# A change to a kernel

A Trainium2 kernel in raw Bass. Each change is traced through the code before it is run; then its result is given, and at the end why.

## The inputs

The reference program's inputs, by name, type and shape:

~~~text
L0_attn_hidden_states: float32 [8, 512, 128]
L0_attn_Wq: float32 [128, 1024]
L0_attn_Wk: float32 [128, 1024]
L0_attn_Wv: float32 [128, 1024]
L0_attn_Wo: float32 [1024, 128]
L0_attn_rel_bias: float32 [32, 16]
L0_ffn_Wg: float32 [8, 128]
L0_ffn_W1: float32 [8, 352, 128]
L0_ffn_W2: float32 [8, 352, 128]
L0_ffn_W3: float32 [8, 128, 352]
L0_c: float32 [8, 128]
L0_wmod: float32 [128, 768]
~~~

## The kernel

This version passes the check below. Parts that the changes do not touch are left out, as marked.

~~~python
from contextlib import ExitStack
import numpy as np
import concourse.bass as bass
from concourse import mybir
F32 = mybir.dt.float32
F32R = mybir.dt.float32r
BF16 = mybir.dt.bfloat16
ALU = mybir.AluOpType
ACT = mybir.ActivationFunctionType
P = 128
B, S, D = 8, 512, 128
H, DK = 16, 64
NP = H // 2
NT = S // P
NBUCKET, MAX_DIST = 32, 128
SAT = 91
BANDW = P + 2 * (SAT - 1)
T1W = S + (NT - 1) * P
NE, HF = 8, 352
EPS = 1e-5
HCH = [(0, 128), (128, 128), (256, 96)]
def bucket(rp):
# ... lines 23 to 47 left out
NLINE = N1 + N2
def raw(ap):
    return ap.bitcast(F32)
def band(kt):
    lo = max(0, kt * P - (SAT - 1))
    hi = min(S, kt * P + P + SAT - 1)
    return lo, hi, lo - (kt * P - (SAT - 1))
def build(nc, x, wq, wk, wv, wo, rel_bias, wg, w1, w2, w3, cT, wmod, onehot, pick, ident, flip,
          out):
    x1_dram = nc.dram_tensor("x1_dram", [B, S, D], F32, kind="Internal").ap()
    line_dram = nc.dram_tensor("line_dram", [H, NLINE], F32, kind="Internal").ap()
    line_bf_dram = nc.dram_tensor("line_bf_dram", [H, N1], BF16, kind="Internal").ap()
    far_dram = nc.dram_tensor("far_dram", [H, 2 * NT, S], F32, kind="Internal").ap()
    with ExitStack() as whole:
        def keep(name, shape, dt=F32):
            return whole.enter_context(nc.sbuf_tensor(name, shape, dt))
        g_attn = keep("g_attn", [P, B, D])
        g_ffn = keep("g_ffn", [P, B, D])
        modT = keep("modT", [P, 6, B])
        stats2 = keep("stats2", [P, B * NT, 6])
        eye = keep("eye", [P, P])
        ps = whole.enter_context(nc.psum_tensor("ps", [P, 8, 512], F32))
# ... lines 70 to 72 left out
def attention(nc, ps, x, wq, wk, wv, wo, rel_bias, cT, wmod, onehot, pick, ident, flip,
              x1_dram, line_dram, line_bf_dram, far_dram, g_attn, g_ffn, modT, stats2, eye):
    with ExitStack() as ctx:
        def sb(name, shape, dt=F32):
            return ctx.enter_context(nc.sbuf_tensor(name, shape, dt))
        def sem(name):
            return ctx.enter_context(nc.semaphore(name))
# ... lines 80 to 88 left out
        h_hi = sb("h_hi", [P, S], F32R)
        h_lo = sb("h_lo", [P, S], F32R)
        h_tmp = sb("h_tmp", [P, S])
# ... lines 92 to 108 left out
        xn = sb("xn", [P, NT, D])
# ... lines 110 to 112 left out
        rstd = sb("rstd", [P, B * NT])
        nmr = sb("nmr", [P, B * NT])
# ... lines 115 to 131 left out
        in_x = sem("in_x"); in_w = sem("in_w"); in_s = sem("in_s"); in_wo = sem("in_wo")
# ... lines 133 to 139 left out
        LINES_BF, FAR_DONE, C_REP, CLEARED = 1, 2, 3, 7
        counted = []
        def stream_sem(name, per_batch):
            s = sem(name)
            counted.append((s, per_batch))
            return s
        x_landed = stream_sem("x_landed", 16)
        xn_ready = stream_sem("xn_ready", 1)
        xt_done = stream_sem("xt_done", 1)
# ... lines 149 to 169 left out
        p_ready = stream_sem("p_ready", 4 * NP)
# ... lines 171 to 185 left out
        ST, MX = ps[:, 0:4, :], ps[:, 4:6, :]
        PV, MISC = ps[:, 6, :], ps[:, 7, :]
        MROWS = DK + NT
        def rows(h):
            return slice(DK * h, DK * h + DK)
        def others(h):
            return slice(DK * (1 - h), DK * (1 - h) + DK)
        def at(b, per_batch, c):
            return (b + 1) * per_batch + c
        FIRST, ROUND, LAST = range(0, 2), [(0, p) for p in range(2, NP)] + [(1, 0), (1, 1)], range(2, NP)
        with nc.Block() as block:
            lowered_lines = [(a, min(a + 512, NLINE + NT * S)) for a in range(0, NLINE + NT * S, 512)]
            NL = len(lowered_lines)
# ... lines 199 to 236 left out
            def _(pool):
                for s, n in counted:
                    pool.sem_inc(s, n)
                nc.gpsimd.memset(minus_ones[:, :], -1.0).then_inc(p_pool, 1)
                nc.gpsimd.memset(row_max[:, :, :], 0.0)
                for i in range(3):
                    nc.gpsimd.memset(small[:, 5 + i, :], EPS if i == 0 else 0.0).then_inc(p_pool, 1)
# ... lines 244 to 246 left out
                def step(ins):
                    n[0] += 1
                    ins.then_inc(d_chain, 1)
                    dve.wait_ge(d_chain, n[0])
# ... lines 251 to 317 left out
            def _(pe):
                pe.wait_ge(in_s, 80)
                for i, (a, e) in enumerate(lowered_lines):
                    if i >= 8:
                        pe.wait_ge(p_act, i - 7)
                    nc.tensor.matmul(ps[0:H, i % 8, 0:e - a], bias_w, onehot_sb[:, a:e],
                                     start=True, stop=True).then_inc(p_pe, 1)
                pe.wait_ge(p_dve, C_REP)
                pe.wait_ge(p_act, NL)
                for j in range(6):
                    ins = nc.tensor.matmul(ps[:, 4, j * B:(j + 1) * B], wmod_sb[:, j * D:(j + 1) * D],
                                           small[:, 4, :], start=True, stop=True)
                ins.then_inc(p_pe, 1)
                for j in range(2):
                    gate = wmod_sb[:, (2 + 3 * j) * D:(3 + 3 * j) * D]
                    for b in range(B):
                        rep = (x_in if b < 4 else x_res)[:, b % 4, :]
                        ins = nc.tensor.matmul(ps[:, 2 * j + b // 4, (b % 4) * D:(b % 4 + 1) * D],
                                               rep, gate, start=True, stop=True)
                ins.then_inc(p_pe, 1)
                pe.wait_ge(flip_bf_ready, 1)
                pe.wait_ge(in_band, 32)
                for n in range(2 * H):
                    if n >= 2:
                        pe.wait_ge(qk_done, n - 1)
                    half = n % 2 * (T1W // 2)
                    nc.tensor.matmul(ps[:, 6 + n % 2, 0:T1W // 2], flip_bf,
                                     bias_qk[:, n // 2, half:half + T1W // 2],
                                     start=True, stop=True).then_inc(qk_flip, 1)
                pe.wait_ge(mod_read, 1)
                for h in range(H):
                    if h >= 2:
                        pe.wait_ge(kq_done, h - 1)
                    nc.tensor.matmul(ps[:, 4 + h % 2, 0:BANDW], flip_sb, bias_kq[:, h, :],
                                     start=True, stop=True).then_inc(kq_flip, 1)
            @block.scalar
            def _(act):
                for i, (a, e) in enumerate(lowered_lines):
                    act.wait_ge(p_pe, i + 1)
                    nc.scalar.activation(lines[:, a:e], ps[0:H, i % 8, 0:e - a], ACT.Copy).then_inc(p_act, 1)
                act.wait_ge(p_act, NL)
                nc.scalar.activation(far_hi, lines[:, NLINE:], ACT.Copy).then_inc(p_act, 1)
                act.wait_ge(in_s, 80)
                nc.scalar.activation(small[:, 1, :], small[:, 0, :], ACT.Exp, scale=-1.0).then_inc(p_act, 1)
                act.wait_ge(stats_ready, 1)
                act.wait_ge(p_pool, 4)
                nc.scalar.activation(nmr[:, :], mean_var[:, :, 1], ACT.Sqrt,
                                     bias=small[:, 5, 0:1]).then_inc(p_act, 1)
                act.wait_ge(in_w, 48)
                for i, hi in enumerate((wqk_h[:, 0, :], wqk_h[:, 1, :], wv_h[:, :])):
                    nc.scalar.activation(hi, w_raw[:, i * H * DK:(i + 1) * H * DK], ACT.Copy).then_inc(p_act, 1)
                for n in range(2 * H):
                    act.wait_ge(qk_flip, n + 1)
                    nc.scalar.activation(
                        bias_qk[:, n // 2, n % 2 * T1W // 2:(n % 2 + 1) * T1W // 2],
                        ps[:, 6 + n % 2, 0:T1W // 2], ACT.Copy).then_inc(qk_done, 1)
        with nc.Block() as block:
# ... lines 375 to 408 left out
                def slot(b, p):
                    place_pair(b, p + 2)
# ... lines 411 to 435 left out
            def _(pool):
                def slot(b, p, outputs=True, scores=True):
                    for h in range(2 if scores else 0):
                        n = 2 * p + h
                        pr = probs[:, p % 2, h]
                        pool.wait_ge(p_ready, at(b, 4 * NP, 4 * p + 2 * h + 2))
                        pool.wait_ge(keys_summed, at(b, H, n))
                        nc.gpsimd.tensor_tensor(
                            half_sum[:, :], pr[:, 0:2, :].rearrange("p t s -> p (t s)"),
                            pr[:, 2:4, :].rearrange("p t s -> p (t s)"), ALU.add).then_inc(half_ready, 1)
                        pool.wait_ge(half_ready, at(b, H, n + 1))
                        pool.wait_ge(sum_mm, at(b, NP, p))
                        nc.gpsimd.tensor_tensor(key_sum[:, h, :], half_sum[:, 0:S], half_sum[:, S:],
                                                ALU.add).then_inc(keys_summed, 1)
                for p in FIRST:
                    slot(0, p)
                with pool.Fori(0, B - 1) as b:
                    for nb, p in ROUND:
                        slot(b + nb, p)
                for p in LAST:
                    slot(B - 1, p)
# ... lines 457 to 459 left out
                def high_tokens(b):
                    act.wait_ge(h_tmp_ready, at(b, 1, 1))
                    act.wait_ge(kq_mm, at(b, 2 * NP, 0))
                    nc.scalar.activation(h_hi[:, :], h_tmp[:, :], ACT.Copy).then_inc(h_hi_ready, 1)
# ... lines 464 to 475 left out
                def high_queries(b, p):
                    act.wait_ge(kq_mm, at(b, 2 * NP, 2 * p + 2))
                    nc.scalar.activation(q_hi[:, :], MISC, ACT.Copy, scale=0.5).then_inc(q_hi_ready, 1)
# ... lines 479 to 541 left out
                def normalise(b):
                    dve.wait_ge(x_landed, at(b, 16, 16))
                    dve.wait_ge(xt_done, at(b, 1, 0))
                    for t in range(NT):
                        at_t = bass.ds(b * NT + t, 1)
                        ins = nc.vector.tensor_scalar(xn[:, t, :], x_in[:, t, :], rstd[:, at_t],
                                                      nmr[:, at_t], ALU.mult, ALU.add)
                    ins.then_inc(xn_ready, 1)
                def modulate(b):
                    dve.wait_ge(xt_done, at(b, 1, 1))
                    dve.wait_ge(h_lo_ready, at(b, 1, 0))
                    dve.wait_ge(h_hi_ready, at(b, 1, 0))
                    nc.vector.tensor_scalar(h_tmp[:, :], MISC, modT[:, 1, bass.ds(b, 1)],
                                            modT[:, 0, bass.ds(b, 1)], ALU.mult, ALU.add).then_inc(h_tmp_ready, 1)
                def low_tokens(b):
                    dve.wait_ge(h_hi_ready, at(b, 1, 1))
                    dve.wait_ge(kq_mm, at(b, 2 * NP, 0))
                    nc.vector.tensor_tensor(h_lo[:, :], h_tmp[:, :], h_hi[:, :].bitcast(F32),
                                            ALU.subtract).then_inc(h_lo_ready, 1)
# ... lines 561 to 675 left out
            def _(pe):
                def transpose_tokens(b):
                    pe.wait_ge(xn_ready, at(b, 1, 1))
                    pe.wait_ge(q_lo_ready, at(b, NP, 0))
                    for t in range(NT):
                        ins = nc.tensor.transpose(MISC[:, t * P:(t + 1) * P], xn[:, t, :], eye[:, :])
                    ins.then_inc(xt_done, 1)
# ... lines 683 to 700 left out
                def project_queries(b, p):
                    pe.wait_ge(k_lo_ready, at(b, NP, p + 1))
                    project(p, 1)
# ... lines 704 to 717 left out
                def maxima_scores(b, p, tiles):
                    for i in tiles:
# ... lines 720 to 727 left out
                        nc.tensor.matmul(MX[:, i % 2, :], qa[:, p % 2, h, t * P:(t + 1) * P],
                                         kab[:, p % 2, h, 0, :], start=True, stop=True).then_inc(mx_mm, 1)
                def scores_a(b, p, u):
                    h, kt0 = u // 2, 2 * (u % 2)
                    pe.wait_ge(p_ready, at(b, 4 * NP, 4 * p + u - 1))
                    for kt in (kt0, kt0 + 1):
                        nc.tensor.matmul(ST[:, kt, :], kab[:, p % 2, h, 0, kt * P:(kt + 1) * P],
                                         qa[:, p % 2, h, :], start=True, stop=False)
# ... lines 736 to 744 left out
                def scores(b, p, u):
                    scores_a(b, p, u)
                    scores_b(b, p, u)
                def weighted_values(b, p, kt):
                    if kt == 0:
                        pe.wait_ge(p_ready, at(b, 4 * NP, 4 * (p + 1)))
                        pe.wait_ge(o_ready, at(b, NP, p))
                    for h in range(2):
# ... lines 753 to 755 left out
                    if kt == NT - 1:
                        ins.then_inc(pv_mm, 1)
                def denominators(b, p, following=True):
                    pe.wait_ge(keys_summed, at(b, H, 2 * (p + 1)))
                    pe.wait_ge(q_lo_ready, at(b, NP, p + 3 if following else NP))
                    if p == 5 and following:
                        pe.wait_ge(h_tmp_ready, at(b, 1, 2))
# ... lines 763 to 768 left out
                def output_projection(b):
# ... lines 770 to 774 left out
                    ins.then_inc(wo_mm, 1)
                def slot(b, p, outputs=True, ahead=True, project=True, prior=True, following=True):
                    transpose_maxima(b, p)
                    if p == 6 and project:
# ... lines 779 to 832 left out
def experts(nc, ps, wg, w1, w2, w3, x1_dram, g_ffn, modT, stats2, eye, out):
    with ExitStack() as ctx:
        def sb(name, shape, dt=F32):
            return ctx.enter_context(nc.sbuf_tensor(name, shape, dt))
        def sem(name):
            return ctx.enter_context(nc.semaphore(name))
        NC = len(HCH)
        w12_raw = sb("w12_raw", [P, 2, NE * HF])
        w12_h = sb("w12_h", [P, 2, NE * HF], F32R)
        w12_l = sb("w12_l", [P, 2, NE * HF], F32R)
        w3_sb = sb("w3_sb", [P, NC, NE, D])
        wg_sb = sb("wg_sb", [P, NE])
        mv = sb("mv", [P, B * NT, 2])
        rstd = sb("rstd2", [P, B * NT])
        nmr = sb("nmr2", [P, B * NT])
        eps = sb("eps2", [P, 1])
        iota = sb("iota", [P, NE])
        x1 = sb("x1", [P, NT, D])
        xn = sb("xn2", [P, NT, D])
        h_hi = sb("h2_hi", [P, S], F32R)
        h_lo = sb("h2_lo", [P, S], F32R)
        h_tmp = sb("h2_tmp", [P, S])
# ... lines 855 to 858 left out
        weight = sb("weight", [P, NT, NE])
        weight2 = sb("weight2", [P, NT, NE])
        act_g = sb("act_g", [P, 2, S])
        hidden = sb("hidden", [P, 2, NC, S])
        acc = sb("acc", [P, 2, NT, D])
        y_out = sb("y_out", [P, NT, D])
        in_w = sem("f_in_w"); in_x = sem("f_in_x"); chain = sem("f_chain")
        chain_seen = sem("f_chain_seen")
        v_ready = sem("f_v_ready"); r_ready = sem("f_r_ready"); p_ready = sem("f_pool")
        wh = sem("f_wh"); wl = sem("f_wl")
        xn_ready = sem("f_xn"); xt_done = sem("f_xt"); hi_ready = sem("f_hi")
        tmp_ready = sem("f_tmp"); lo_ready = sem("f_lo"); gate_mm = sem("f_gate_mm")
        g_mm = sem("f_g_mm"); u_mm = sem("f_u_mm"); silu_ready = sem("f_silu"); hid_ready = sem("f_hid")
        y_mm = sem("f_y_mm"); y_added = sem("f_y_added"); out_ready = sem("f_out"); stored = sem("f_stored")
        NU = NE * NC
        with nc.Block() as block:
            @block.sync
            def _(sp):
                sp.dma_start(wg_sb[:, :], wg).then_inc(in_w, 16)
                for c, (r0, n) in enumerate(HCH):
                    sp.dma_start(w3_sb[0:n, c, :, :], w3[r0:r0 + n]).then_inc(in_w, 16)
                for i, w in enumerate((w1, w2)):
                    sp.dma_start(w12_raw[:, i, :], w).then_inc(in_w, 16)
                with sp.Fori(0, B) as b:
                    sp.wait_ge(out_ready, b)
                    sp.dma_start(x1[:, :, :], x1_dram[bass.ds(b, 1)].rearrange("o (t p) d -> p (o t) d", p=P)
                                 ).then_inc(in_x, 16)
                    sp.wait_ge(out_ready, b + 1)
                    sp.dma_start(out[bass.ds(b, 1)].rearrange("o (t p) d -> p (o t) d", p=P), y_out[:, :, :]
                                 ).then_inc(stored, 16)
                sp.wait_ge(stored, 16 * B)
            @block.gpsimd
            def _(pool):
                nc.gpsimd.memset(eps[:, :], EPS).then_inc(p_ready, 1)
                for e in range(NE):
                    nc.gpsimd.memset(iota[:, e:e + 1], float(e)).then_inc(p_ready, 1)
            @block.scalar
            def _(act):
                act.wait_ge(v_ready, 1)
                act.wait_ge(p_ready, 1)
                nc.scalar.activation(nmr[:, :], mv[:, :, 1], ACT.Sqrt, bias=eps[:, 0:1]).then_inc(r_ready, 1)
                act.wait_ge(in_w, 96)
                for i in range(2):
                    nc.scalar.activation(w12_h[:, i, :], w12_raw[:, i, :], ACT.Copy).then_inc(wh, 1)
                with act.Fori(0, B) as b:
                    act.wait_ge(xt_done, b + 1)
                    act.wait_ge(u_mm, b * NU)
                    nc.scalar.activation(h_hi[:, :], ps[:, 6, :], ACT.Identity, scale=modT[:, 4, bass.ds(b, 1)],
                                         bias=modT[:, 3, bass.ds(b, 1)]).then_inc(hi_ready, 1)
                    for i in range(NU):
                        n = HCH[i % NC][1]
                        act.wait_ge(g_mm, b * NU + i + 1)
                        act.wait_ge(hid_ready, b * NU + max(i - 1, 0))
                        nc.scalar.activation(act_g[0:n, i % 2, :], ps[0:n, 2 * (i % 2), :], ACT.Silu
                                             ).then_inc(silu_ready, 1)
            @block.vector
            def _(dve):
                for t in range(B * NT):
                    ins = nc.vector.bn_aggr(mv[:, t, :], stats2[:, t, :])
                ins.then_inc(v_ready, 1)
                dve.wait_ge(r_ready, 1)
                nc.vector.reciprocal(rstd[:, :], nmr[:, :]).then_inc(chain, 1)
                dve.wait_ge(chain, 1)
                nc.vector.scalar_tensor_tensor(out=nmr[:, :], in0=mv[:, :, 1], scalar=EPS, in1=rstd[:, :],
                                               op0=ALU.add, op1=ALU.mult).then_inc(chain, 1)
                dve.wait_ge(chain, 2)
                nc.vector.scalar_tensor_tensor(out=nmr[:, :], in0=nmr[:, :], scalar=-0.5, in1=rstd[:, :],
                                               op0=ALU.mult, op1=ALU.mult).then_inc(chain, 1)
                dve.wait_ge(chain, 3)
                nc.vector.scalar_tensor_tensor(out=rstd[:, :], in0=nmr[:, :], scalar=1.5, in1=rstd[:, :],
                                               op0=ALU.add, op1=ALU.mult).then_inc(chain, 1)
                dve.wait_ge(chain, 4)
                nc.vector.scalar_tensor_tensor(out=nmr[:, :], in0=mv[:, :, 0], scalar=-1.0, in1=rstd[:, :],
                                               op0=ALU.mult, op1=ALU.mult).then_inc(chain, 1)
                dve.wait_ge(chain, 5)
                for i in range(2):
                    dve.wait_ge(wh, i + 1)
                    nc.vector.tensor_tensor(w12_l[:, i, :], w12_raw[:, i, :], w12_h[:, i, :].bitcast(F32),
                                            ALU.subtract).then_inc(wl, 1)
                dve.wait_ge(p_ready, 1 + NE)
                PER = 7
                with dve.Fori(0, B) as b:
                    n = [0]
                    def step(ins):
                        n[0] += 1
                        ins.then_inc(chain, 1)
                        dve.wait_ge(chain, b * PER + 5 + n[0]).then_inc(chain_seen, 1)
                    dve.wait_ge(in_x, b * 16 + 16)
                    dve.wait_ge(xt_done, b)
                    for t in range(NT):
                        ins = nc.vector.tensor_scalar(xn[:, t, :], x1[:, t, :], rstd[:, bass.ds(b * NT + t, 1)],
                                                      nmr[:, bass.ds(b * NT + t, 1)], ALU.mult, ALU.add)
                    ins.then_inc(xn_ready, 1)
                    dve.wait_ge(xt_done, b + 1)
                    dve.wait_ge(gate_mm, b)
                    nc.vector.tensor_scalar(h_tmp[:, :], ps[:, 7, :], modT[:, 4, bass.ds(b, 1)],
                                            modT[:, 3, bass.ds(b, 1)], ALU.mult, ALU.add).then_inc(tmp_ready, 1)
                    dve.wait_ge(tmp_ready, b + 1)
                    dve.wait_ge(hi_ready, b + 1)
                    dve.wait_ge(u_mm, b * NU)
                    nc.vector.tensor_tensor(h_lo[:, :], h_tmp[:, :], h_hi[:, :].bitcast(F32),
                                            ALU.subtract).then_inc(lo_ready, 1)
                    dve.wait_ge(gate_mm, b + 1)
                    step(nc.vector.tensor_copy(score[:, :, :].rearrange("p t e -> p (t e)"), ps[:, 6, 0:NT * NE]))
# ... lines 963 to 969 left out
                    for t in range(NT):
                        for k, w in enumerate((weight, weight2)):
# ... lines 972 to 974 left out
                    step(nc.vector.tensor_tensor(weight[:, :, :], weight[:, :, :], weight2[:, :, :], ALU.add))
                    def add_expert(e):
                        dve.wait_ge(y_mm, b * NE + e + 1)
                        for t in range(NT):
                            y = ps[:, 4 + e % 2, t * D:(t + 1) * D]
                            if e == 0:
                                ins = nc.vector.tensor_scalar(acc[:, 0, t, :], y, weight[:, t, 0:1], None, ALU.mult)
                            else:
                                ins = nc.vector.scalar_tensor_tensor(
                                    out=acc[:, e % 2, t, :], in0=y, scalar=weight[:, t, e:e + 1],
                                    in1=acc[:, (e - 1) % 2, t, :], op0=ALU.mult, op1=ALU.add)
                        ins.then_inc(y_added, 1)
                        dve.wait_ge(y_added, b * NE + e + 1)
                    for i in range(NU):
                        e, c = i // NC, i % NC
                        rows = HCH[c][1]
                        dve.wait_ge(silu_ready, b * NU + i + 1)
                        dve.wait_ge(u_mm, b * NU + i + 1)
                        dve.wait_ge(y_mm, b * NE + max(e - 1, 0))
                        nc.vector.tensor_tensor(hidden[0:rows, e % 2, c, :], ps[0:rows, 2 * (i % 2) + 1, :],
                                                act_g[0:rows, i % 2, :], ALU.mult).then_inc(hid_ready, 1)
                        if c == NC - 1 and e:
                            add_expert(e - 1)
                    add_expert(NE - 1)
                    dve.wait_ge(stored, b * 16)
                    gate = g_ffn[:, bass.ds(b, 1), :].to_broadcast([P, NT, D])
                    step(nc.vector.tensor_tensor(acc[:, 0, :, :], acc[:, 1, :, :], gate, ALU.mult))
                    nc.vector.tensor_tensor(y_out[:, :, :], acc[:, 0, :, :], x1[:, :, :], ALU.add).then_inc(out_ready, 1)
            @block.tensor
            def _(pe):
                pe.wait_ge(in_w, 96)
                pe.wait_ge(wl, 2)
                with pe.Fori(0, B) as b:
                    pe.wait_ge(xn_ready, b + 1)
                    for copy in range(2):
                        for t in range(NT):
                            ins = nc.tensor.transpose(ps[:, 6 + copy, t * P:(t + 1) * P], xn[:, t, :], eye[:, :])
                    ins.then_inc(xt_done, 1)
                    pe.wait_ge(lo_ready, b + 1)
                    pe.wait_ge(hi_ready, b + 1)
                    for t in range(NT):
                        ins = nc.tensor.matmul(ps[:, 6, t * NE:(t + 1) * NE], h_tmp[:, t * P:(t + 1) * P], wg_sb[:, :],
                                               start=True, stop=True)
                    ins.then_inc(gate_mm, 1)
                    def down(e):
                        pe.wait_ge(hid_ready, b * NU + NC * (e + 1))
                        pe.wait_ge(y_added, b * NE + max(e - 1, 0))
                        for t in range(NT):
                            for c, (r0, n) in enumerate(HCH):
                                ins = nc.tensor.matmul(ps[:, 4 + e % 2, t * D:(t + 1) * D],
                                                       hidden[0:n, e % 2, c, t * P:(t + 1) * P], w3_sb[0:n, c, e, :],
                                                       start=c == 0, stop=c == NC - 1)
                        ins.then_inc(y_mm, 1)
                    for i in range(NU):
                        e, c = i // NC, i % NC
                        r0, n = HCH[c]
                        pe.wait_ge(hid_ready, b * NU + max(i - 1, 0))
                        for k, s in enumerate((g_mm, u_mm)):
                            dst = ps[0:n, 2 * (i % 2) + k, :]
                            col = slice(e * HF + r0, e * HF + r0 + n)
                            nc.tensor.matmul(dst, w12_h[:, k, col], h_hi[:, :], start=True, stop=False)
                            nc.tensor.matmul(dst, w12_h[:, k, col], h_lo[:, :], start=False, stop=False)
                            nc.tensor.matmul(dst, w12_l[:, k, col], h_hi[:, :], start=False, stop=True).then_inc(s, 1)
                        if c == 0 and e:
                            down(e - 1)
                    down(NE - 1)
def kernel(L0_attn_hidden_states, L0_attn_Wq, L0_attn_Wk, L0_attn_Wv, L0_attn_Wo, L0_attn_rel_bias,
           L0_ffn_Wg, L0_ffn_W1, L0_ffn_W2, L0_ffn_W3, L0_c, L0_wmod):
    import concourse.bacc as bacc
    from concourse.bass_utils import run_bass_kernel_spmd
    def flat(w):
        return np.ascontiguousarray(np.asarray(w).transpose(2, 0, 1).reshape(D, NE * HF))
    arrays = {
        "x": L0_attn_hidden_states, "wq": L0_attn_Wq, "wk": L0_attn_Wk, "wv": L0_attn_Wv, "wo": L0_attn_Wo,
        "rel_bias": L0_attn_rel_bias, "wg": np.asarray(L0_ffn_Wg).T,
        "w1": flat(L0_ffn_W1), "w2": flat(L0_ffn_W2), "w3": np.asarray(L0_ffn_W3).transpose(2, 0, 1),
        "cT": np.asarray(L0_c).T, "wmod": L0_wmod, **shape_constants(),
    }
    arrays = {k: np.ascontiguousarray(a) for k, a in arrays.items()}
    nc = bacc.Bacc("TRN2", target_bir_lowering=False, num_devices=1, dynamic_dma_scratch_size=1024)
    args = {k: nc.dram_tensor(k, a.shape, mybir.dt.from_np(a.dtype), kind="ExternalInput").ap()
            for k, a in arrays.items()}
    out = nc.dram_tensor("out", [B, S, D], F32, kind="ExternalOutput").ap()
    build(nc, **args, out=out)
    return run_bass_kernel_spmd(nc, [arrays], core_ids=[0]).results[0]["out"]
~~~

## The check

Each version is built for the chip and then run in the instruction-level simulator with its race detector on. The run must end, and the outputs must be finite and agree with the reference within bounds. A version can fail by a data race, a semaphore race, a deadlock, NaN or inf, wrong values, a read of memory that it has not written, or a refusal by the build. The simulator fills memory that was never written with NaN and refuses most reads of bytes that still belong to an earlier tile. The race detector takes semaphore waits and drains, with what follows from them, as order. Queue order serves between TensorE's matmuls and transposes, except in the row-tile case below; on another engine it does not order a compute instruction's write after an earlier compute instruction's read, whatever the distance. It also counts as data races, when nothing orders them, two engines on one PSUM bank and 32-partition quadrant, reads included; two matmuls from different row tiles of one tiling mode into one bank and quadrant; and two Pool instructions in which different Q7 cores both read or both write the same 16 partitions, the cores being counted from each operand's start partition. A wait on an engine's compute instruction covers its earlier compute instructions. Most reads of SBUF or PSUM bytes last written under another tensor's name are refused, padding included.

## Change 1, to the kernel above

~~~diff
--- before.py
+++ after.py
@@ -837,6 +837,9 @@
         def sem(name):
             return ctx.enter_context(nc.semaphore(name))
         NC = len(HCH)
+        NU = NE * NC
+        NSLICE = 4
+        SL = NE * HF // NSLICE
         w12_raw = sb("w12_raw", [P, 2, NE * HF])
         w12_h = sb("w12_h", [P, 2, NE * HF], F32R)
         w12_l = sb("w12_l", [P, 2, NE * HF], F32R)
@@ -847,118 +850,160 @@
         nmr = sb("nmr2", [P, B * NT])
         eps = sb("eps2", [P, 1])
         iota = sb("iota", [P, NE])
-        x1 = sb("x1", [P, NT, D])
+        x1 = sb("x1", [P, 2, NT, D])
         xn = sb("xn2", [P, NT, D])
-        h_hi = sb("h2_hi", [P, S], F32R)
-        h_lo = sb("h2_lo", [P, S], F32R)
+        h_hi = sb("h2_hi", [P, 2, S], F32R)
+        h_lo = sb("h2_lo", [P, 2, S], F32R)
         h_tmp = sb("h2_tmp", [P, S])
         score = sb("score", [P, NT, NE])
         best = sb("best", [P, NT, 8])
         best_at = sb("best_at", [P, NT, 8], mybir.dt.uint32)
         best_f = sb("best_f", [P, NT, 2])
-        weight = sb("weight", [P, NT, NE])
+        weight1 = sb("weight1", [P, NT, NE])
         weight2 = sb("weight2", [P, NT, NE])
+        weight = sb("weight", [P, 2, NT, NE])
         act_g = sb("act_g", [P, 2, S])
         hidden = sb("hidden", [P, 2, NC, S])
         acc = sb("acc", [P, 2, NT, D])
+        gated = sb("gated", [P, NT, D])
         y_out = sb("y_out", [P, NT, D])
-        in_w = sem("f_in_w"); in_x = sem("f_in_x"); chain = sem("f_chain")
+        in_w12 = [sem(f"f_in_w12_{j}") for j in range(NSLICE)]; in_w3 = sem("f_in_w3"); in_wg = sem("f_in_wg")
+        v_ready = sem("f_v_ready"); r_ready = sem("f_r_ready"); consts = sem("f_consts")
+        w_hi = sem("f_w_hi"); w_lo = sem("f_w_lo")
+        chain = sem("f_chain")
         chain_seen = sem("f_chain_seen")
-        v_ready = sem("f_v_ready"); r_ready = sem("f_r_ready"); p_ready = sem("f_pool")
-        wh = sem("f_wh"); wl = sem("f_wl")
-        xn_ready = sem("f_xn"); xt_done = sem("f_xt"); hi_ready = sem("f_hi")
-        tmp_ready = sem("f_tmp"); lo_ready = sem("f_lo"); gate_mm = sem("f_gate_mm")
-        g_mm = sem("f_g_mm"); u_mm = sem("f_u_mm"); silu_ready = sem("f_silu"); hid_ready = sem("f_hid")
-        y_mm = sem("f_y_mm"); y_added = sem("f_y_added"); out_ready = sem("f_out"); stored = sem("f_stored")
-        NU = NE * NC
+        counted = []
+        def stream_sem(name, per_batch):
+            s = sem(name)
+            counted.append((s, per_batch))
+            return s
+        x1_landed = stream_sem("f_x1_landed", 16)
+        xn_ready = stream_sem("f_xn_ready", 1)
+        xt_done = stream_sem("f_xt_done", 1)
+        tmp_ready = stream_sem("f_tmp_ready", 1)
+        hi_ready = stream_sem("f_hi_ready", 1)
+        lo_ready = stream_sem("f_lo_ready", 1)
+        gate_mm = stream_sem("f_gate_mm", 1)
+        score_read = stream_sem("f_score_read", 1)
+        g_mm = stream_sem("f_g_mm", NU)
+        u_mm = stream_sem("f_u_mm", NU)
+        silu_ready = stream_sem("f_silu_ready", NU)
+        hid_ready = stream_sem("f_hid_ready", NU)
+        y_mm = stream_sem("f_y_mm", NE)
+        y_added = stream_sem("f_y_added", NE)
+        gated_ready = stream_sem("f_gated_ready", 1)
+        out_ready = stream_sem("f_out_ready", 1)
+        stored = stream_sem("f_stored", 16)
+        def at(b, per_batch, c):
+            return (b + 1) * per_batch + c
+        X_AT, T_AT, MOD_AT, LOW_AT, GATE_AT, TOP_AT = 3, 6, 7, 9, 12, 13
+        def rounds(engine, one_round):
+            with engine.Fori(0, B // 2) as i:
+                for par in range(2):
+                    one_round(i, 2 * i + par, par)
         with nc.Block() as block:
             @block.sync
             def _(sp):
-                sp.dma_start(wg_sb[:, :], wg).then_inc(in_w, 16)
+                def load_x1(par, source):
+                    sp.dma_start(x1[:, par, :, :],
+                                 x1_dram[bass.ds(source, 1)].rearrange("o (t p) d -> p (o t) d", p=P)
+                                 ).then_inc(x1_landed, 16)
+                load_x1(0, 0)
+                for j in range(NSLICE):
+                    for i, w in enumerate((w1, w2)):
+                        sp.dma_start(w12_raw[:, i, j * SL:(j + 1) * SL], w[:, j * SL:(j + 1) * SL]
+                                     ).then_inc(in_w12[j], 16)
+                    if j == 0:
+                        sp.dma_start(wg_sb[:, :], wg).then_inc(in_wg, 16)
                 for c, (r0, n) in enumerate(HCH):
-                    sp.dma_start(w3_sb[0:n, c, :, :], w3[r0:r0 + n]).then_inc(in_w, 16)
-                for i, w in enumerate((w1, w2)):
-                    sp.dma_start(w12_raw[:, i, :], w).then_inc(in_w, 16)
-                with sp.Fori(0, B) as b:
-                    sp.wait_ge(out_ready, b)
-                    sp.dma_start(x1[:, :, :], x1_dram[bass.ds(b, 1)].rearrange("o (t p) d -> p (o t) d", p=P)
-                                 ).then_inc(in_x, 16)
-                    sp.wait_ge(out_ready, b + 1)
+                    sp.dma_start(w3_sb[0:n, c, :, :], w3[r0:r0 + n]).then_inc(in_w3, 16)
+                def one_round(i, b, par):
+                    sp.wait_ge(out_ready, at(b, 1, 0))
+                    load_x1(1 - par, (b + 1) % B)
+                    sp.wait_ge(out_ready, at(b, 1, 1))
                     sp.dma_start(out[bass.ds(b, 1)].rearrange("o (t p) d -> p (o t) d", p=P), y_out[:, :, :]
                                  ).then_inc(stored, 16)
-                sp.wait_ge(stored, 16 * B)
+                rounds(sp, one_round)
+                sp.wait_ge(stored, at(B, 16, 0))
+                sp.wait_ge(x1_landed, at(B, 16, 16))
             @block.gpsimd
             def _(pool):
-                nc.gpsimd.memset(eps[:, :], EPS).then_inc(p_ready, 1)
+                for s, n in counted:
+                    pool.sem_inc(s, n)
+                nc.gpsimd.memset(eps[:, :], EPS).then_inc(consts, 1)
                 for e in range(NE):
-                    nc.gpsimd.memset(iota[:, e:e + 1], float(e)).then_inc(p_ready, 1)
+                    nc.gpsimd.memset(iota[:, e:e + 1], float(e)).then_inc(consts, 1)
             @block.scalar
             def _(act):
                 act.wait_ge(v_ready, 1)
-                act.wait_ge(p_ready, 1)
+                act.wait_ge(consts, 1)
                 nc.scalar.activation(nmr[:, :], mv[:, :, 1], ACT.Sqrt, bias=eps[:, 0:1]).then_inc(r_ready, 1)
-                act.wait_ge(in_w, 96)
-                for i in range(2):
-                    nc.scalar.activation(w12_h[:, i, :], w12_raw[:, i, :], ACT.Copy).then_inc(wh, 1)
-                with act.Fori(0, B) as b:
-                    act.wait_ge(xt_done, b + 1)
-                    act.wait_ge(u_mm, b * NU)
-                    nc.scalar.activation(h_hi[:, :], ps[:, 6, :], ACT.Identity, scale=modT[:, 4, bass.ds(b, 1)],
-                                         bias=modT[:, 3, bass.ds(b, 1)]).then_inc(hi_ready, 1)
-                    for i in range(NU):
-                        n = HCH[i % NC][1]
-                        act.wait_ge(g_mm, b * NU + i + 1)
-                        act.wait_ge(hid_ready, b * NU + max(i - 1, 0))
-                        nc.scalar.activation(act_g[0:n, i % 2, :], ps[0:n, 2 * (i % 2), :], ACT.Silu
-                                             ).then_inc(silu_ready, 1)
+                def high_tokens(b, par):
+                    act.wait_ge(tmp_ready, at(b, 1, 1))
+                    act.wait_ge(u_mm, at(b, NU, 1 - NU))
+                    nc.scalar.activation(h_hi[:, par, :], h_tmp[:, :], ACT.Copy).then_inc(hi_ready, 1)
+                def silu(b, i):
+                    n = HCH[i % NC][1]
+                    act.wait_ge(g_mm, at(b, NU, i + 1))
+                    act.wait_ge(hid_ready, at(b, NU, i - 1))
+                    nc.scalar.activation(act_g[0:n, i % 2, :], ps[0:n, 2 * (i % 2), :], ACT.Silu
+                                         ).then_inc(silu_ready, 1)
+                for j in range(NSLICE):
+                    act.wait_ge(in_w12[j], 32)
+                    nc.scalar.activation(w12_h[:, :, j * SL:(j + 1) * SL], w12_raw[:, :, j * SL:(j + 1) * SL],
+                                         ACT.Copy).then_inc(w_hi, 1)
+                    if j == 0:
+                        high_tokens(0, 0)
+                silu(0, 0)
+                def one_round(i, b, par):
+                    for u in range(1, NU):
+                        silu(b, u)
+                        if u == MOD_AT:
+                            high_tokens(b + 1, 1 - par)
+                    silu(b + 1, 0)
+                rounds(act, one_round)
             @block.vector
             def _(dve):
+                steps = [0]
+                SETUP, PER = 5 + 5, 5
+                turn = [None]
+                def step(ins):
+                    steps[0] += 1
+                    done = steps[0] if turn[0] is None else SETUP + turn[0] * 2 * PER + steps[0]
+                    ins.then_inc(chain, 1)
+                    dve.wait_ge(chain, done).then_inc(chain_seen, 1)
                 for t in range(B * NT):
                     ins = nc.vector.bn_aggr(mv[:, t, :], stats2[:, t, :])
                 ins.then_inc(v_ready, 1)
                 dve.wait_ge(r_ready, 1)
-                nc.vector.reciprocal(rstd[:, :], nmr[:, :]).then_inc(chain, 1)
-                dve.wait_ge(chain, 1)
-                nc.vector.scalar_tensor_tensor(out=nmr[:, :], in0=mv[:, :, 1], scalar=EPS, in1=rstd[:, :],
-                                               op0=ALU.add, op1=ALU.mult).then_inc(chain, 1)
-                dve.wait_ge(chain, 2)
-                nc.vector.scalar_tensor_tensor(out=nmr[:, :], in0=nmr[:, :], scalar=-0.5, in1=rstd[:, :],
-                                               op0=ALU.mult, op1=ALU.mult).then_inc(chain, 1)
-                dve.wait_ge(chain, 3)
-                nc.vector.scalar_tensor_tensor(out=rstd[:, :], in0=nmr[:, :], scalar=1.5, in1=rstd[:, :],
-                                               op0=ALU.add, op1=ALU.mult).then_inc(chain, 1)
-                dve.wait_ge(chain, 4)
-                nc.vector.scalar_tensor_tensor(out=nmr[:, :], in0=mv[:, :, 0], scalar=-1.0, in1=rstd[:, :],
-                                               op0=ALU.mult, op1=ALU.mult).then_inc(chain, 1)
-                dve.wait_ge(chain, 5)
-                for i in range(2):
-                    dve.wait_ge(wh, i + 1)
-                    nc.vector.tensor_tensor(w12_l[:, i, :], w12_raw[:, i, :], w12_h[:, i, :].bitcast(F32),
-                                            ALU.subtract).then_inc(wl, 1)
-                dve.wait_ge(p_ready, 1 + NE)
-                PER = 7
-                with dve.Fori(0, B) as b:
-                    n = [0]
-                    def step(ins):
-                        n[0] += 1
-                        ins.then_inc(chain, 1)
-                        dve.wait_ge(chain, b * PER + 5 + n[0]).then_inc(chain_seen, 1)
-                    dve.wait_ge(in_x, b * 16 + 16)
-                    dve.wait_ge(xt_done, b)
-                    for t in range(NT):
-                        ins = nc.vector.tensor_scalar(xn[:, t, :], x1[:, t, :], rstd[:, bass.ds(b * NT + t, 1)],
-                                                      nmr[:, bass.ds(b * NT + t, 1)], ALU.mult, ALU.add)
+                step(nc.vector.reciprocal(rstd[:, :], nmr[:, :]))
+                step(nc.vector.scalar_tensor_tensor(out=nmr[:, :], in0=mv[:, :, 1], scalar=EPS, in1=rstd[:, :],
+                                                    op0=ALU.add, op1=ALU.mult))
+                step(nc.vector.scalar_tensor_tensor(out=nmr[:, :], in0=nmr[:, :], scalar=-0.5, in1=rstd[:, :],
+                                                    op0=ALU.mult, op1=ALU.mult))
+                step(nc.vector.scalar_tensor_tensor(out=rstd[:, :], in0=nmr[:, :], scalar=1.5, in1=rstd[:, :],
+                                                    op0=ALU.add, op1=ALU.mult))
+                step(nc.vector.scalar_tensor_tensor(out=nmr[:, :], in0=mv[:, :, 0], scalar=-1.0, in1=rstd[:, :],
+                                                    op0=ALU.mult, op1=ALU.mult))
+                def normalise(b, par, source):
+                    dve.wait_ge(x1_landed, at(b, 16, 16))
+                    dve.wait_ge(xt_done, at(b, 1, 0))
+                    for t in range(NT):
+                        at_t = bass.ds(source * NT + t, 1)
+                        ins = nc.vector.tensor_scalar(xn[:, t, :], x1[:, par, t, :], rstd[:, at_t],
+                                                      nmr[:, at_t], ALU.mult, ALU.add)
                     ins.then_inc(xn_ready, 1)
-                    dve.wait_ge(xt_done, b + 1)
-                    dve.wait_ge(gate_mm, b)
-                    nc.vector.tensor_scalar(h_tmp[:, :], ps[:, 7, :], modT[:, 4, bass.ds(b, 1)],
-                                            modT[:, 3, bass.ds(b, 1)], ALU.mult, ALU.add).then_inc(tmp_ready, 1)
-                    dve.wait_ge(tmp_ready, b + 1)
-                    dve.wait_ge(hi_ready, b + 1)
-                    dve.wait_ge(u_mm, b * NU)
-                    nc.vector.tensor_tensor(h_lo[:, :], h_tmp[:, :], h_hi[:, :].bitcast(F32),
+                def modulate(b, source):
+                    dve.wait_ge(xt_done, at(b, 1, 1))
+                    dve.wait_ge(gate_mm, at(b, 1, 0))
+                    nc.vector.tensor_scalar(h_tmp[:, :], ps[:, 7, :], modT[:, 4, bass.ds(source, 1)],
+                                            modT[:, 3, bass.ds(source, 1)], ALU.mult, ALU.add).then_inc(tmp_ready, 1)
+                def low_tokens(b, par):
+                    dve.wait_ge(hi_ready, at(b, 1, 1))
+                    nc.vector.tensor_tensor(h_lo[:, par, :], h_tmp[:, :], h_hi[:, par, :].bitcast(F32),
                                             ALU.subtract).then_inc(lo_ready, 1)
-                    dve.wait_ge(gate_mm, b + 1)
+                def top_two(b, par):
+                    dve.wait_ge(gate_mm, at(b, 1, 1))
                     step(nc.vector.tensor_copy(score[:, :, :].rearrange("p t e -> p (t e)"), ps[:, 6, 0:NT * NE]))
                     for t in range(NT):
                         ins = nc.vector.max(best[:, t, :], score[:, t, :])
@@ -968,76 +1013,128 @@
                     step(ins)
                     step(nc.vector.tensor_copy(best_f[:, :, :], best_at[:, :, 0:2]))
                     for t in range(NT):
-                        for k, w in enumerate((weight, weight2)):
+                        for k, w in enumerate((weight1, weight2)):
                             ins = nc.vector.tensor_scalar(w[:, t, :], iota[:, :], best_f[:, t, k:k + 1],
                                                           best[:, t, k:k + 1], ALU.is_equal, ALU.mult)
                     step(ins)
-                    step(nc.vector.tensor_tensor(weight[:, :, :], weight[:, :, :], weight2[:, :, :], ALU.add))
-                    def add_expert(e):
-                        dve.wait_ge(y_mm, b * NE + e + 1)
-                        for t in range(NT):
-                            y = ps[:, 4 + e % 2, t * D:(t + 1) * D]
-                            if e == 0:
-                                ins = nc.vector.tensor_scalar(acc[:, 0, t, :], y, weight[:, t, 0:1], None, ALU.mult)
-                            else:
-                                ins = nc.vector.scalar_tensor_tensor(
-                                    out=acc[:, e % 2, t, :], in0=y, scalar=weight[:, t, e:e + 1],
-                                    in1=acc[:, (e - 1) % 2, t, :], op0=ALU.mult, op1=ALU.add)
-                        ins.then_inc(y_added, 1)
-                        dve.wait_ge(y_added, b * NE + e + 1)
-                    for i in range(NU):
-                        e, c = i // NC, i % NC
-                        rows = HCH[c][1]
-                        dve.wait_ge(silu_ready, b * NU + i + 1)
-                        dve.wait_ge(u_mm, b * NU + i + 1)
-                        dve.wait_ge(y_mm, b * NE + max(e - 1, 0))
-                        nc.vector.tensor_tensor(hidden[0:rows, e % 2, c, :], ps[0:rows, 2 * (i % 2) + 1, :],
-                                                act_g[0:rows, i % 2, :], ALU.mult).then_inc(hid_ready, 1)
-                        if c == NC - 1 and e:
-                            add_expert(e - 1)
-                    add_expert(NE - 1)
-                    dve.wait_ge(stored, b * 16)
+                    nc.vector.tensor_tensor(weight[:, par, :, :], weight1[:, :, :], weight2[:, :, :],
+                                            ALU.add).then_inc(score_read, 1)
+                def hide(b, i):
+                    e, c = i // NC, i % NC
+                    n = HCH[c][1]
+                    dve.wait_ge(silu_ready, at(b, NU, i + 1))
+                    dve.wait_ge(u_mm, at(b, NU, i + 1))
+                    dve.wait_ge(y_mm, at(b, NE, e - 1))
+                    nc.vector.tensor_tensor(hidden[0:n, e % 2, c, :], ps[0:n, 2 * (i % 2) + 1, :],
+                                            act_g[0:n, i % 2, :], ALU.mult).then_inc(hid_ready, 1)
+                def add_expert(b, par, e):
+                    dve.wait_ge(y_mm, at(b, NE, e + 1))
+                    dve.wait_ge(y_added, at(b, NE, e))
+                    for t in range(NT):
+                        y = ps[:, 4 + e % 2, t * D:(t + 1) * D]
+                        if e == 0:
+                            ins = nc.vector.tensor_scalar(acc[:, 0, t, :], y, weight[:, par, t, 0:1], None, ALU.mult)
+                        else:
+                            ins = nc.vector.scalar_tensor_tensor(
+                                out=acc[:, e % 2, t, :], in0=y, scalar=weight[:, par, t, e:e + 1],
+                                in1=acc[:, (e - 1) % 2, t, :], op0=ALU.mult, op1=ALU.add)
+                    ins.then_inc(y_added, 1)
+                def output(b, par):
                     gate = g_ffn[:, bass.ds(b, 1), :].to_broadcast([P, NT, D])
-                    step(nc.vector.tensor_tensor(acc[:, 0, :, :], acc[:, 1, :, :], gate, ALU.mult))
-                    nc.vector.tensor_tensor(y_out[:, :, :], acc[:, 0, :, :], x1[:, :, :], ALU.add).then_inc(out_ready, 1)
+                    dve.wait_ge(y_added, at(b, NE, NE))
+                    nc.vector.tensor_tensor(gated[:, :, :], acc[:, 1, :, :], gate, ALU.mult).then_inc(gated_ready, 1)
+                    dve.wait_ge(gated_ready, at(b, 1, 1))
+                    dve.wait_ge(stored, at(b, 16, 0))
+                    nc.vector.tensor_tensor(y_out[:, :, :], gated[:, :, :], x1[:, par, :, :], ALU.add
+                                            ).then_inc(out_ready, 1)
+                def low_weights(j):
+                    dve.wait_ge(w_hi, j + 1)
+                    cols = slice(j * SL, (j + 1) * SL)
+                    nc.vector.tensor_tensor(w12_l[:, :, cols], w12_raw[:, :, cols],
+                                            w12_h[:, :, cols].bitcast(F32), ALU.subtract).then_inc(w_lo, 1)
+                normalise(0, 0, 0)
+                modulate(0, 0)
+                low_weights(0)
+                low_tokens(0, 0)
+                dve.wait_ge(consts, 1 + NE)
+                for j in range(1, NSLICE):
+                    low_weights(j)
+                top_two(0, 0)
+                hide(0, 0)
+                def one_round(i, b, par):
+                    if par == 0:
+                        turn[0], steps[0] = i, 0
+                    following = (b + 1) % B
+                    for u in range(1, NU + 1):
+                        hide(b, u)
+                        if u == X_AT:
+                            normalise(b + 1, 1 - par, following)
+                        if u == MOD_AT:
+                            modulate(b + 1, following)
+                        if u == LOW_AT:
+                            low_tokens(b + 1, 1 - par)
+                        if u == TOP_AT:
+                            top_two(b + 1, 1 - par)
+                        if u % NC == 2 and u > NC:
+                            add_expert(b, par, u // NC - 1)
+                    add_expert(b, par, NE - 1)
+                    output(b, par)
+                rounds(dve, one_round)
             @block.tensor
             def _(pe):
-                pe.wait_ge(in_w, 96)
-                pe.wait_ge(wl, 2)
-                with pe.Fori(0, B) as b:
-                    pe.wait_ge(xn_ready, b + 1)
-                    for copy in range(2):
-                        for t in range(NT):
-                            ins = nc.tensor.transpose(ps[:, 6 + copy, t * P:(t + 1) * P], xn[:, t, :], eye[:, :])
+                def transpose_tokens(b):
+                    pe.wait_ge(xn_ready, at(b, 1, 1))
+                    pe.wait_ge(tmp_ready, at(b, 1, 0))
+                    for t in range(NT):
+                        ins = nc.tensor.transpose(ps[:, 7, t * P:(t + 1) * P], xn[:, t, :], eye[:, :])
                     ins.then_inc(xt_done, 1)
-                    pe.wait_ge(lo_ready, b + 1)
-                    pe.wait_ge(hi_ready, b + 1)
+                def gate_scores(b):
+                    pe.wait_ge(tmp_ready, at(b, 1, 1))
+                    pe.wait_ge(score_read, at(b, 1, 0))
                     for t in range(NT):
                         ins = nc.tensor.matmul(ps[:, 6, t * NE:(t + 1) * NE], h_tmp[:, t * P:(t + 1) * P], wg_sb[:, :],
                                                start=True, stop=True)
                     ins.then_inc(gate_mm, 1)
-                    def down(e):
-                        pe.wait_ge(hid_ready, b * NU + NC * (e + 1))
-                        pe.wait_ge(y_added, b * NE + max(e - 1, 0))
-                        for t in range(NT):
-                            for c, (r0, n) in enumerate(HCH):
-                                ins = nc.tensor.matmul(ps[:, 4 + e % 2, t * D:(t + 1) * D],
-                                                       hidden[0:n, e % 2, c, t * P:(t + 1) * P], w3_sb[0:n, c, e, :],
-                                                       start=c == 0, stop=c == NC - 1)
-                        ins.then_inc(y_mm, 1)
-                    for i in range(NU):
-                        e, c = i // NC, i % NC
-                        r0, n = HCH[c]
-                        pe.wait_ge(hid_ready, b * NU + max(i - 1, 0))
-                        for k, s in enumerate((g_mm, u_mm)):
-                            dst = ps[0:n, 2 * (i % 2) + k, :]
-                            col = slice(e * HF + r0, e * HF + r0 + n)
-                            nc.tensor.matmul(dst, w12_h[:, k, col], h_hi[:, :], start=True, stop=False)
-                            nc.tensor.matmul(dst, w12_h[:, k, col], h_lo[:, :], start=False, stop=False)
-                            nc.tensor.matmul(dst, w12_l[:, k, col], h_hi[:, :], start=False, stop=True).then_inc(s, 1)
-                        if c == 0 and e:
-                            down(e - 1)
-                    down(NE - 1)
+                def chunk(b, par, i):
+                    e, c = i // NC, i % NC
+                    r0, n = HCH[c]
+                    pe.wait_ge(hid_ready, at(b, NU, i - 1))
+                    for k, s in enumerate((g_mm, u_mm)):
+                        dst = ps[0:n, 2 * (i % 2) + k, :]
+                        col = slice(e * HF + r0, e * HF + r0 + n)
+                        nc.tensor.matmul(dst, w12_h[:, k, col], h_hi[:, par, :], start=True, stop=False)
+                        nc.tensor.matmul(dst, w12_h[:, k, col], h_lo[:, par, :], start=False, stop=False)
+                        nc.tensor.matmul(dst, w12_l[:, k, col], h_hi[:, par, :], start=False, stop=True).then_inc(s, 1)
+                def down(b, e):
+                    pe.wait_ge(hid_ready, at(b, NU, NC * (e + 1)))
+                    pe.wait_ge(y_added, at(b, NE, e - 1))
+                    for t in range(NT):
+                        for c, (r0, n) in enumerate(HCH):
+                            ins = nc.tensor.matmul(ps[:, 4 + e % 2, t * D:(t + 1) * D],
+                                                   hidden[0:n, e % 2, c, t * P:(t + 1) * P], w3_sb[0:n, c, e, :],
+                                                   start=c == 0, stop=c == NC - 1)
+                    ins.then_inc(y_mm, 1)
+                transpose_tokens(0)
+                pe.wait_ge(in_wg, 16)
+                gate_scores(0)
+                pe.wait_ge(lo_ready, at(0, 1, 1))
+                pe.wait_ge(w_lo, 1)
+                chunk(0, 0, 0)
+                pe.wait_ge(w_lo, NSLICE)
+                pe.wait_ge(in_w3, 16 * NC)
+                def one_round(i, b, par):
+                    for u in range(1, NU):
+                        if u == T_AT:
+                            transpose_tokens(b + 1)
+                        if u == GATE_AT:
+                            gate_scores(b + 1)
+                        chunk(b, par, u)
+                        if u % NC == 0:
+                            down(b, u // NC - 1)
+                    pe.wait_ge(lo_ready, at(b, 1, 2))
+                    chunk(b + 1, 1 - par, 0)
+                    down(b, NE - 1)
+                rounds(pe, one_round)
 def kernel(L0_attn_hidden_states, L0_attn_Wq, L0_attn_Wk, L0_attn_Wv, L0_attn_Wo, L0_attn_rel_bias,
            L0_ffn_Wg, L0_ffn_W1, L0_ffn_W2, L0_ffn_W3, L0_c, L0_wmod):
     import concourse.bacc as bacc
~~~

### Trace

1. Hunks in order.
 - Names: `NU`, `NSLICE = 4`, `SL = 704`.
 - Buffers: `x1`, `h_hi`, `h_lo` and `weight` gain a parity axis; `weight1` and `gated` are new.
 - Semaphores: DMA semaphores split into `in_w12[j]`, `in_wg`, `in_w3`. Stream semaphores are seeded with one batch's count by `pool.sem_inc(s, n)`; `at(b, n, c) = (b+1)*n + c`.
 - Sync: first x1 load, weight slices, then per round a load of the next batch and a store.
 - Scalar: sliced weight copies, `high_tokens` from `h_tmp`, silu one chunk ahead.
 - Vector: setup chain, `normalise`, `modulate`, `low_tokens`, `top_two`, `hide`, `add_expert`, `output`, pipelined across batches.
 - Tensor: bank 7 transposes, bank 6 gate scores, banks 0-3 chunks, banks 4-5 `down`.

2. Space. Growth is 2 KiB for `x1`, 4 KiB for `h_hi`/`h_lo`, 2 KiB for `gated` and small weights. The large items (`w12_*` 67,584 bytes, `w3_sb` and `hidden` 12,288 each) stay well under the roughly 208 KiB that the Trainium skill's SBUF page gives as usable. Closed.

3. Does the vector chain count match? Setup has five steps. `top_two` prints steps for the copy, the maxima and indices, `best_f` and the weights. The old `PER = 7` also counted the weight sum and the gate product, both no longer steps, so 5 remains. `SETUP = 10`, and each two-batch trip adds 10: trip 0 waits 11..20, trip 3 waits 41..50. The few lines inside `top_two` left out are unchanged. Closed.

4. Can chunks overwrite PSUM early? `chunk(b, i)` waits `hid_ready >= at(b, NU, i-1)`. For b=0, i=1 that is 24+0, and banks 2,3 are fresh. For b=1, i=0 (issued in round 0) it is 47: the seed plus hides 0..22, so banks 0,1, last used by chunk 22, are free; silu 22 precedes hide 22. For i=1 of b=1 it is 48, so chunk 23 is consumed. The same holds at b=7 with chunk 0 of the dummy batch 8. Closed by that wait.

5. `hide(b, 24)` has e=8, c=0, bank 1, `hidden` slot 0. Its waits are `at(b,24,25)`, the next batch's first chunk, and `y_mm >= at(b,8,7)`, which means downs 0..6 are done, and down 6 was the last reader of slot 0. `down(b,7)` reads slot 1. `down` waits `at(b,8,e-1)`: for e=0 of b=1 this is 15, the seed plus seven adds, covering bank 4's expert 6. Closed.

6. Is there a cycle in the pipeline? In round 0, normalise follows hide 3, the transposes precede chunk 6, modulate follows hide 7, high tokens follow silu 7, low tokens follow hide 9, the gate precedes chunk 12, and `top_two` follows hide 13. Every producer comes earlier in unit order. `add_expert` 0..6 fall at u=5,8,...,23, and `down` 6 follows chunk 21. `hide(b,24)` needs chunk 0 of b+1, whose `lo_ready` came at u=9. `down(b,7)` needs `y_added` for six experts, the sixth added at u=20. No cycle.

7. Same-engine vector hazards. `weight[:, par]` is written in `top_two(b)` and read at `add_expert(b, 0)`; the path is a later hide's `hid_ready`, PE's `down`, then `y_mm`, covering the earlier write. `gated` read in `output(b)` precedes its rewrite by the same path in the next batch. `h_tmp` read by `low_tokens` is covered through later hides; PE's read by `gate_mm`, the scalar read by `hi_ready`. `acc[:, 1]` rewriting is behind `gated_ready`. Closed.

8. High and low token slots. `high_tokens(b+1)` waits `u_mm >= (b+2)*24 - 23 = (b+1)*24 + 1`, so batch b's first chunk has finished and batch b-1, the slot's last user, with it. Low tokens follow `hi_ready`. Closed.

9. Semaphores shared between DMAs. Each `in_w12[j]` takes two DMAs and is waited on for the full 32; `in_w3` is waited on for 48 of 48; `in_wg` takes one. `stored`: output(b+1) waits for every earlier store before `out_ready` lets the next store start. Closed. The remaining one is `x1_landed`.

10. Can two x1 loads be in flight together? The sync stream issues `load_x1(0, 0)`, then the weight DMAs, none waited for. Round 0 then does `sp.wait_ge(out_ready, at(b, 1, 0))`, which is 1, met by the pool's seed alone, and issues `load_x1(1 - par, (b + 1) % B)` into slot 1 on the same semaphore. Nothing between the two loads waits on `x1_landed`, on `xn_ready` or on any instruction that used load 0.

11. What does the reader wait for? `normalise(0, 0, 0)` has `dve.wait_ge(x1_landed, at(b, 16, 16))`, which is 32: seed 16 plus 16 more. The second 16 may be load 0's, load 1's, or a mixture. The Trainium skill's DMA page says completion is not FIFO per issuing engine and that two DMAs in flight on one semaphore let the later one's increments fill the earlier one's count. So the wait can pass while part of `x1[:, 0]` has not landed. The weight DMAs queued between give no completion order. `xt_done` in the same function is met by its seed (1), so it does not help.

12. Does the fault persist in later rounds? Load b+1 in round b waits `out_ready >= b+1`. For b=1 that is output(0), which follows the normalise of batch 1, which waited for load 1. From then on one load is outstanding at a time: after round 7 the total is 16+9*16=160, equal to `at(B,16,16)`. Only the start is open, but it is on every schedule that the second load can start before the first has been awaited.

13. Seeds in the same block. Waits met by a seed alone, such as `tmp_ready >= 1` before the first transposes or `score_read >= 1`, have their next increment causally behind that wait, so no other increment can stand in. The seeds close; `x1_landed` is the exception, since load 1 needs only the `out_ready` seed.

14. Weighing. Bank use, parity slots, counts and pipeline order close. The one open place is `x1_landed >= 32`, which increments of two unordered DMAs can meet. The read of `x1[:, 0]` is then not ordered after its load either, but the ambiguity lies in the wait itself. The forecast is a semaphore race at the first normalise.

Verdict before the run: it fails with a semaphore race (chance of passing: 10 in 100).

### Result

The version failed with a semaphore race.

~~~text
SemaphoreRace: DVE (I-5065) waits for semaphore $174 f_x1_landed >= 32, which can be met by SP (I-4641) (incremented it to 32) and also by SP (I-4668) (incremented it to 48): on hardware the wait may pass after either.
~~~

## Trying a fix

Steps 10 to 12 found this: DVE's `f_x1_landed >= 32` in `normalise(0, 0, 0)` can be met by I-4641, load 0, or I-4668, load 1, which brings the count to 48. Sync must await load 0 before issuing load 1.

~~~diff
--- before.py
+++ after.py
@@ -920,4 +920,5 @@
                 def one_round(i, b, par):
                     sp.wait_ge(out_ready, at(b, 1, 0))
+                    sp.wait_ge(x1_landed, at(b, 16, 16))
                     load_x1(1 - par, (b + 1) % B)
                     sp.wait_ge(out_ready, at(b, 1, 1))
~~~

Round b now waits for the seed and loads 0 to b, 16 * (b + 2), before load b+1 can start, so its increments follow all those that the vector wait counts. Round 0 waits for 32, which needs only the seed and load 0, so no cycle arises; later rounds find the count already reached. No count or space total changes. The remaining risk is a hazard in the rewritten pipeline that this early error hid. Chance of passing: 86 in 100.

The patched version passed the check.

The run confirms that one wait before each next load removes the race and ends the run with right values; on a chip it was not run. This cures the fault, giving up the overlap of loads 0 and 1. In later rounds `out_ready` already gives that order. "Sync must await load 0" is too strong: a semaphore for each `x1` slot, with its own counts, would also separate them.

## Why change 1 failed

An increment that a wait does not count is safe when it is ordered after that wait or after the increments that it counts; load 1's was neither. The Trainium skill's DMA page gives the ground: of two DMAs in flight on one semaphore, the later can fill the earlier's count. Before the change, load b waited for `out_ready >= b`, behind the previous batch's `in_x` wait.

On a chip. A chip could read stale data here: the same page reports stale partitions, seen on trn2 in one test program, from this sharing.

The trace in hindsight. Steps 10 and 11 decided it, and they hold. Step 13 is too general: `chunk(0, 1)` waits for `hid_ready >= 24`, which the seed alone meets, yet the next increment, `hide(0, 0)`, needs only chunk 0 and silu 0 and is not behind that wait. Its conclusion still holds there, because `silu(0, 0)` waits for `hid_ready >= 23`, so `hide(0, 0)` comes after the seed. Step 3 rested partly on left-out lines inside `top_two`. The patched version keeps the pipeline, the parity slots and the step counts, so in the simulator the doubts closed in steps 3 to 9 stay closed. No second fault showed.

To carry over. When a load is prefetched on the semaphore that an earlier load also increments, check that its start is ordered after the earlier load's full count or after the consumer's wait for that count; otherwise give the two loads separate semaphores, or let the consumer wait for the full count of both. A wait that a seed alone meets gives neither order.
